# A change to a kernel

A Trainium2 kernel in raw Bass. Each change is traced through the code before it is run; then its result is given, and at the end why.

## The inputs

The reference program's inputs, by name, type and shape:

~~~text
x: float32 [32, 128, 128]
ctx_1024: float32 [32, 128, 128]
L0_xattn_Wq: float32 [128, 128]
L0_xattn_Wk: float32 [128, 128]
L0_xattn_Wv: float32 [128, 128]
L0_xattn_gru_wih: float32 [384, 128]
L0_xattn_gru_whh: float32 [384, 128]
L0_xattn_gru_bih: float32 [384]
L0_xattn_gru_bhh: float32 [384]
L0_xattn_slot_norm_w: float32 [128]
L0_xattn_input_norm_w: float32 [128]
L0_ffn_Wg: float32 [128, 8]
L0_ffn_W1: float32 [8, 128, 512]
L0_ffn_b1: float32 [8, 512]
L0_ffn_W2: float32 [8, 512, 128]
L0_ffn_b2: float32 [8, 128]
~~~

## The kernel

This version passes the check below. Parts that the changes do not touch are left out, as marked.

~~~python
from contextlib import ExitStack
import concourse.bass as bass
from concourse import mybir
F32 = mybir.dt.float32
BF16 = mybir.dt.bfloat16
U32 = mybir.dt.uint32
I32 = mybir.dt.int32
ALU = mybir.AluOpType
ACT = mybir.ActivationFunctionType
AX = mybir.AxisListType
P = 128
def xattn_moe_kernel(nc, x, ctx, proj, gru, columns, Wg, W1, b1, W2, b2, out):
    B, S, D = x.shape
    E, _, F = W1.shape
    TOP = 2
    T = B * S
    CAP = 2 * TOP * T // E
    NTOK = T // P
    GB = 4
    NG = B // GB
    LANES = 4
    ROUNDS = NG // LANES
    ITERS = 3
    GW = GB * S
    FC = F // P
    TILES = TOP * T // P + E - 1
    NJ = TILES + TILES % 2
    SCALE = float(D) ** -0.5
    QS = CAP // P
    INVALID = 16384.0
    ln_dram = nc.dram_tensor("ln_rows", [T, D], F32, kind="Internal").ap()
    y_dram = nc.dram_tensor("expert_rows", [TOP * T, D], F32, kind="Internal").ap()
    bias_dram = nc.dram_tensor("bias_parts", [3, E * D], BF16, kind="Internal").ap()
# ... lines 34 to 36 left out
    with ExitStack() as stack:
        def sb(name, shape, dt=F32):
            return stack.enter_context(nc.sbuf_tensor(name, shape, dt))
        def psum(name):
            return stack.enter_context(nc.psum_tensor(name, [P, 512], F32))
        def sem(name):
            return stack.enter_context(nc.semaphore(name))
        def lane_sems(name):
            return [sem(f"{name}{l}") for l in range(LANES)]
        ident = sb("ident", [P, P])
        ones_col = sb("ones_col", [P, 1])
        ones_bf = sb("ones_bf", [P, P], BF16)
        before = sb("before", [P, P], BF16)
        zeros = sb("zeros", [P, 2048])
        neg_half = sb("neg_half", [P, GB])
        proj_in = sb("proj_in", [P, 3, D])
        gru_in = sb("gru_in", [P, 2, 3, D])
# ... lines 54 to 96 left out
        NP = TOP * NTOK
        iota_i = sb("iota_i", [P, P], I32)
        iota_f = sb("iota_f", [P, P])
        row_i = sb("row_i", [P, 1], I32)
        row_f = sb("row_f", [P, 1])
        steps128 = sb("steps128", [P, QS])
        restart = sb("restart", [P, E, NTOK])
        at = sb("at", [P, TOP, NTOK])
        mask = sb("mask", [P, TOP, E, NTOK], BF16)
        upto = sb("upto", [P, TOP, E, NTOK])
        place = sb("place", [P, TOP, E, NTOK])
        pos = sb("pos", [P, TOP, NTOK])
        keep = sb("keep", [P, TOP, NTOK])
        filled = sb("filled", [P, E])
        compare = sb("compare", [P, NP, QS])
        tiles_of = sb("tiles_of", [P, E])
        tile_end = sb("tile_end", [P, E])
        tile_base = sb("tile_base", [P, E])
        base_of = sb("base_of", [P, TOP, NTOK])
        depth = sb("depth", [P, TOP, NTOK])
        in_tile = sb("in_tile", [P, NP])
        which = sb("which", [P, NP])
        hot_row = [sb(f"hot_row{b}", [P, 8, P], BF16) for b in range(2)]
        hot_tile = [sb(f"hot_tile{b}", [P, 8, NJ], BF16) for b in range(2)]
        hot_value = [sb(f"hot_value{b}", [P, 8, 2 * NJ], BF16) for b in range(2)]
        zero_bf = sb("zero_bf", [P, 2 * NJ], BF16)
        rows_f = sb("rows_f", [P, NJ])
        rows_g = sb("rows_g", [P, NJ])
        rows_e = sb("rows_e", [P, NJ])
        to_rows = sb("to_rows", [P, NJ], U32)
# ... lines 127 to 129 left out
        tile_expert = sb("tile_expert", [1, NJ], I32)
# ... lines 131 to 135 left out
        RB = 4
# ... lines 137 to 143 left out
        bank_rz, bank_last, bank_hn, bank_xn = (psum(f"bank_{n}") for n in ("rz", "last", "hn", "xn"))
        bank_rows = lane_bank[2:4]
        bank_out = lane_bank[0:2]
        bank_hid = [bank_rz, bank_last]
        s_ident, s_const = sem("ident_set"), sem("const_set")
        s_wload, s_gload, s_wmoe, s_bload = sem("w_loaded"), sem("gru_w_loaded"), sem("moe_w_loaded"), sem("bias_loaded")
        s_wp, s_we = sem("w_product"), sem("w_evacuated")
        s_bcol = sem("bias_columns")
        s_bpart, s_bstore, s_brow, s_bzero = (sem("bias_part"), sem("bias_parts_stored"),
                                             sem("bias_rows_loaded"), sem("bias_rows_zeroed"))
        s_yzero = sem("y_zeroed")
        s_iota, s_iotaf = sem("iotas"), sem("iotas_float")
        s_route, s_mask, s_count = sem("routing_step"), sem("mask"), sem("counts")
        s_hot, s_hott, s_hotuse, s_table, s_texp = sem("one_hots"), sem("tile_one_hots"), sem("one_hots_used"), sem("table"), sem("tile_expert")
        s_shift, s_gexp = sem("logits_shifted"), sem("gate_exps")
        s_gate = sem("gates_step")
        s_go = sem("rows_may_move")
        s_fcol, s_tcol = sem("from_column"), sem("to_column")
        s_rows = [sem(f"rows_gathered{b}") for b in range(RB)]
# ... lines 163 to 193 left out
        def nth(l, n):
            return LANES * n + l + 1
        def wait_h(eng, l, n):
            if n % ITERS == 0:
                eng.wait_ge(s_h0, nth(l, n // ITERS))
            else:
                eng.wait_ge(s_h, nth(l, n - 1))
        ITER = ["score", "attend", "gates", "update"]
        CYCLE = len(ITER) * ITERS + 1
        LEAD_IN = 3
        SLOTS = LEAD_IN + CYCLE * ROUNDS + LANES
# ... lines 205 to 226 left out
        def at_slot(slot):
            return {stage: lrn for (t, stage), lrn in plan.items() if t == slot}
        def num(q, w):
            return q * RB + w
        def turn_of(q, w):
            return q + w // RB
        def wait_pos(eng, s, value):
            if not isinstance(value, int) or value > 0:
                eng.wait_ge(s, value)
        LEAD = 4
        def run_tiles(eng, step):
            last_q = (TILES - 1 - LEAD) // RB
            def plain(j):
                step(j // RB, j % RB, lambda k: 0 <= j + k < TILES)
            for j in range(RB):
                plain(j)
            with eng.Fori(1, last_q) as q:
                for w in range(RB):
                    step(q, w, lambda k: True)
            for j in range(RB * last_q, TILES + 1):
                plain(j)
        def group(t, g):
            return t[:, GB * g:GB * g + GB, :]
        def product_of(l, b):
            at = (D + 1) * (b % 3)
            return (lane_bank[l] if b < 3 else bank_last)[:, at:at + D + 1]
        block = stack.enter_context(nc.Block())
        @block.sync
        def _(sp):
# ... lines 256 to 271 left out
            sp.wait_ge(s_bstore, 48)
            sp.wait_ge(s_bzero, 1)
            sp.dma_start(b_rows[0:3, :], bias_dram).then_inc(s_brow, 16)
            sp.wait_ge(s_const, 1)
            ROWS_AT_ONCE = P * (2048 // D)
            for k in range(TOP * T // ROWS_AT_ONCE):
                sp.dma_start(y_dram[k * ROWS_AT_ONCE:(k + 1) * ROWS_AT_ONCE, :].rearrange("(p n) d -> p (n d)", p=P),
                             zeros[:, :]).then_inc(s_yzero, 16)
            for slot in range(SLOTS):
                now = at_slot(slot)
                if "route" in now:
# ... lines 283 to 292 left out
                        sp.dma_start(group(x2, g), x_g[g]).then_inc(s_xload[l], 16)
            for b in range(RB):
                sp.wait_ge(s_back[b], 16 * len(range(b, TILES, RB)))
            sp.wait_ge(s_yzero, 16 * (TOP * T // ROWS_AT_ONCE))
            y_c = y_dram.rearrange("(c k b s) d -> c k s b d", c=TOP, b=GB, s=P)
            out_g = out.rearrange("(g b) s d -> g s b d", b=GB)
            def load_results(k):
                if k >= LANES:
                    sp.wait_ge(s_both, k - LANES + 1)
                sp.dma_start(v[k % LANES][:, :, 0:D], y_c[0, k]).then_inc(s_yload[k % LANES], 16)
                sp.dma_start(c_in[k % LANES][:, :, :], y_c[1, k]).then_inc(s_yload[k % LANES], 16)
# ... lines 304 to 312 left out
        def _(pe):
            pe.wait_ge(s_wload, 32)
            pe.matmul(bank_rz[:, 0:P], proj_in[:, 0, :], proj_in[:, 1, :], start=True, stop=True).then_inc(s_wp, 1)
            pe.wait_ge(s_ident, 2)
            def turn(bank, src):
                for b in range(GB):
                    last = pe.transpose(bank[:, b * P:(b + 1) * P], src[:, b, :], ident[:, :])
                return last
            def turn_context(l, r):
                pe.wait_ge(s_cn, nth(l, r))
                if r:
                    pe.wait_ge(s_uTe, nth(l, ITERS * r - 1))
                turn(lane_bank[l], work[l]).then_inc(s_cT, 1)
            def turn_x(l, r):
                pe.wait_ge(s_xn_, nth(l, r))
                if r:
                    pe.wait_ge(s_x2, nth(l, r - 1))
                    turn(lane_bank[l], work[l]).then_inc(s_xT, 1)
                else:
                    if l:
                        pe.wait_ge(s_h0, l)
                    turn(bank_hn, uT[l]).then_inc(s_xT, 1)
            def project_kq(l, r, _):
                pe.wait_ge(s_cTe, nth(l, r))
                pe.wait_ge(s_we, 3)
                pe.matmul(lane_bank[l][:, :], wkq[:, :], prob[l][:, :, :], start=True, stop=True)\
                    .then_inc(s_kq, 1)
            for slot in range(SLOTS):
# ... lines 341 to 439 left out
                if gates:
                    l, _, n = gates
                    if l or n:
                        pe.wait_ge(s_npre, nth(l, n) - 1)
                    pe.matmul(bank_xn[:, :], wihT[:, 2, :], uT[l][:, :, :], start=True, stop=True)\
                        .then_inc(s_XN, 1)
            pe.wait_ge(s_const, 3)
            for c in range(TOP):
                pe.wait_ge(s_mask, c + 1)
                pe.matmul(bank_hid[c][:, 0:E * NTOK], before[:, :], mask[:, c], start=True, stop=True)
                pe.matmul(bank_hid[c][:, E * NTOK:2 * E * NTOK], ones_bf[:, :], mask[:, c],
                          start=True, stop=True).then_inc(s_count, 1)
            table = bank_hn[:, 0:2 * NJ]
            pe.wait_ge(s_iotaf, 5)
            pe.matmul(table, zero_bf[:, 0:P], zero_bf[:, :], start=True, stop=False).then_inc(s_hotuse, 2)
            with pe.Fori(0, NP // 16) as q:
                for b in range(2):
                    pe.wait_ge(s_hot, 2 * q + b + 1)
                    for i in range(8):
                        last = pe.matmul(table, hot_row[b][:, i, :], hot_value[b][:, i, :],
                                         start=False, stop=False)
                    last.then_inc(s_hotuse, 1)
            pe.matmul(table, zero_bf[:, 0:P], zero_bf[:, :], start=False, stop=True).then_inc(s_table, 1)
            pe.wait_ge(s_brow, 16)
            pe.wait_ge(s_texp, 1)
            def turn_rows(q, w):
                pe.wait_ge(s_rows[w % RB], 16 * (turn_of(q, w) + 1))
                wait_pos(pe, s_xe, num(q, w) - 1)
                pe.transpose(bank_rows[w % 2][:, 0:P], rows[w % RB][:, :], ident[:, :]).then_inc(s_xp, 1)
            def first_layer(q, w):
                pe.wait_ge(s_w1, num(q, w) + 1)
                pe.wait_ge(s_xe, num(q, w) + 1)
                wait_pos(pe, s_ge, num(q, w) - 1)
                for c in range(FC):
                    last = pe.matmul(bank_hid[w % 2][:, c * P:(c + 1) * P], w1_now[w % 2][:, c * P:(c + 1) * P],
                                     rowsT[w % 2][:, :], start=True, stop=True)
                last.then_inc(s_hp, 1)
            def second_layer(q, w):
                e = pe.value_load(tile_expert[0:1, bass.ds(num(q, w), 1)], min_val=0, max_val=E - 1)
                pe.wait_ge(s_ge, num(q, w) + 1)
                wait_pos(pe, s_ye, num(q, w) - 1)
                pe.matmul(bank_out[w % 2][:, 0:D], ones_bf[:, :], b_rows[:, bass.ds(e * D, D)],
                          start=True, stop=False)
                for c in range(FC):
                    last = pe.matmul(bank_out[w % 2][:, 0:D], hiddenT[w % 2][:, c, :],
                                     w2_flat[:, bass.ds(e * F + c * D, D)], start=False, stop=(c == FC - 1))
                last.then_inc(s_yp, 1)
# ... lines 487 to 489 left out
            def pe_step(q, w, has):
                if has(1):
                    first_layer(q, w + 1)
                if has(2):
                    turn_rows(q, w + 2)
                if has(0):
                    second_layer(q, w)
# ... lines 497 to 499 left out
            def copy_context(l, r):
                act.wait_ge(s_cT, nth(l, r))
                act.activation(prob[l][:, :, :], lane_bank[l][:, :], ACT.Copy).then_inc(s_cTe, 1)
            def copy_x(l, r):
                act.wait_ge(s_xT, nth(l, r))
                act.activation(hT[l][:, :, :], (lane_bank[l] if r else bank_hn)[:, :], ACT.Copy).then_inc(s_h0, 1)
            def copy_kq(l, r, _):
                act.wait_ge(s_kq, nth(l, r))
                act.wait_ge(s_bcol, 3)
                act.activation(kq[l][:, :, :], lane_bank[l][:, :], ACT.Copy, scale=slot_scale[:, :])\
                    .then_inc(s_kqe, 1)
# ... lines 511 to 580 left out
            def copy_rows(q, w):
                act.wait_ge(s_xp, num(q, w) + 1)
                wait_pos(act, s_hp, num(q, w) - 1)
                act.activation(rowsT[w % 2][:, :], bank_rows[w % 2][:, 0:P], ACT.Copy).then_inc(s_xe, 1)
            def gelu(q, w):
                act.wait_ge(s_hp, num(q, w) + 1)
                wait_pos(act, s_yp, num(q, w) - 1)
                for c in range(FC):
                    last = act.activation(hiddenT[w % 2][:, c, :], bank_hid[w % 2][:, c * P:(c + 1) * P], ACT.Gelu,
                                          bias=w1_now[w % 2][:, F + c:F + c + 1])
                last.then_inc(s_ge, 1)
            copy_rows(0, 0)
            copy_rows(0, 1)
            def act_step(q, w, has):
                if has(0):
                    gelu(q, w)
                if has(2):
                    copy_rows(q, w + 2)
            run_tiles(act, act_step)
        @block.vector
        def _(dve):
            def spread(column):
                return column[:, :].unsqueeze(2).to_broadcast([P, GB, P])
            def bank3(bank):
                return bank[:, :].rearrange("p (b s) -> p b s", b=GB)
            def first3(l):
                return lane_bank[l][:, 0:3 * (D + 1)].rearrange("p (b d) -> p b d", b=3)
            dve.wait_ge(s_wload, 32)
            dve.tensor_tensor(bias_rz[:, :], col_in[:, 0:2], col_in[:, 3:5], ALU.add).then_inc(s_we, 1)
            dve.wait_ge(s_we, 1)
            dve.tensor_scalar(bias_rz[:, :], bias_rz[:, :], 0.5, None, ALU.mult).then_inc(s_bcol, 1)
            dve.tensor_scalar(bias_hn[:, :], col_in[:, 5:6], 0.5, None, ALU.mult).then_inc(s_bcol, 1)
            dve.tensor_scalar(slot_scale[:, :], col_in[:, 6:7], SCALE, None, ALU.mult).then_inc(s_bcol, 1)
            dve.tensor_scalar(wvT[:, :], proj_in[:, 2, :], col_in[:, 7:8], None, ALU.mult).then_inc(s_we, 1)
            dve.wait_ge(s_wp, 1)
            dve.tensor_scalar(wkq[:, :], bank_rz[:, 0:P], col_in[:, 7:8], None, ALU.mult).then_inc(s_we, 1)
            dve.wait_ge(s_gload, 16)
            dve.tensor_scalar(whhT[:, 2, :], whhT[:, 2, :], 0.5, None, ALU.mult).then_inc(s_we, 1)
            def bias_parts():
                dve.wait_ge(s_bload, 16)
                dve.tensor_copy(b_parts[:, 0, :], b_in[:, :]).then_inc(s_bpart, 1)
                dve.wait_ge(s_bpart, 1)
                dve.tensor_tensor(b_rest[:, 0, :], b_in[:, :], b_parts[:, 0, :], ALU.subtract).then_inc(s_bpart, 1)
                dve.wait_ge(s_bpart, 2)
                dve.tensor_copy(b_parts[:, 1, :], b_rest[:, 0, :]).then_inc(s_bpart, 1)
                dve.wait_ge(s_bpart, 3)
                dve.tensor_tensor(b_rest[:, 1, :], b_rest[:, 0, :], b_parts[:, 1, :], ALU.subtract)\
                    .then_inc(s_bpart, 1)
                dve.wait_ge(s_bpart, 4)
                dve.tensor_copy(b_parts[:, 2, :], b_rest[:, 1, :]).then_inc(s_bpart, 1)
            def moments_of(g, l, times, st, mo, ve):
                for b in range(GB):
                    last = dve.bn_stats(stats[l][:, b, :], x2[:, GB * g + b, :])
                last.then_inc(st, 1)
                dve.wait_ge(st, times)
                for b in range(GB):
                    last = dve.bn_aggr(moments[l][:, b, :], stats[l][:, b, :])
                last.then_inc(mo, 1)
                dve.wait_ge(mo, times)
                dve.tensor_scalar(rstd[l][:, :], moments[l][:, :, 1], 1e-5, None, ALU.add).then_inc(ve, 1)
            def normed(g, l, to, done):
                for b in range(GB):
                    last = dve.tensor_scalar(to[:, b, :], x2[:, GB * g + b, :], moments[l][:, b, 0:1],
                                             rstd[l][:, b:b + 1], ALU.subtract, ALU.mult)
                last.then_inc(done, 1)
            def norm_x2(l, r, _):
                dve.wait_ge(s_frs, nth(l, r))
                dve.wait_ge(s_uT, nth(l, ITERS * (r + 1) + (-1 if r + 1 == ROUNDS else 1)))
                normed(LANES * r + l, l, work[l], s_fln)
            def mean_square(l, r, _):
                dve.wait_ge(s_csq, nth(l, r))
                dve.tensor_scalar(crms[l][:, :], csum[l][:, :], 1.0 / D, 1e-6, ALU.mult, ALU.add)\
                    .then_inc(s_cms, 1)
            def measure_x(l, r, _):
                dve.wait_ge(s_xload[l], 16 * (r + 1))
                moments_of(LANES * r + l, l, nth(l, r), s_xst, s_xmo, s_xve)
            def norm_x(l, r, _):
                dve.wait_ge(s_xrs, nth(l, r))
                if r:
                    dve.wait_ge(s_cT, nth(l, r))
                normed(LANES * r + l, l, work[l] if r else uT[l], s_xn_)
# ... lines 662 to 676 left out
            for slot in range(SLOTS):
# ... lines 678 to 686 left out
                if attend:
                    l, _, n = attend
                    dve.wait_ge(s_exp, nth(l, n))
                    dve.tensor_reduce(zsum[l][:, :], prob[l][:, :, :], AX.X, ALU.add).then_inc(s_zs, 1)
                    dve.wait_ge(s_zs, nth(l, n))
                    dve.reciprocal(zinv[l][:, :], zsum[l][:, :]).then_inc(s_zi, 1)
# ... lines 693 to 752 left out
                if score:
                    l, _, n = score
                    dve.wait_ge(s_scT, nth(l, n))
                    dve.tensor_reduce(peak[l][:, :], bank3(lane_bank[l]), AX.X, ALU.max).then_inc(s_pk, 1)
                    dve.wait_ge(s_pk, nth(l, n))
                    dve.tensor_tensor(prob[l][:, :, :], bank3(lane_bank[l]), spread(peak[l]), ALU.subtract)\
# ... lines 759 to 773 left out
            def link(ins):
                steps[0] += 1
                ins.then_inc(s_route, 1)
                dve.wait_ge(s_route, steps[0])
            def per_token(t):
                return t.unsqueeze(1).to_broadcast([P, E, NTOK])
            def per_expert(t):
                return t.unsqueeze(2).to_broadcast([P, E, NTOK])
            dve.wait_ge(s_topi, NG)
            dve.wait_ge(s_iotaf, 5)
            for c in range(TOP):
                link(dve.tensor_copy(at[:, c, :], top8_at[:, :, c]))
            for c in range(TOP):
                dve.tensor_tensor(mask[:, c], per_token(at[:, c, :]), per_expert(iota_f[:, 0:E]), ALU.is_equal)\
                    .then_inc(s_mask, 1)
            dve.tensor_tensor(exps[:, :, :], logits[:, :, :], top8[:, :, 0:1].to_broadcast([P, NTOK, E]),
                              ALU.subtract).then_inc(s_shift, 1)
            dve.tensor_tensor(exp2[:, :], top8[:, :, 1], top8[:, :, 0], ALU.subtract).then_inc(s_shift, 1)
            dve.wait_ge(s_mask, 2)
            for c in range(TOP):
                in_tile_count = bank_hid[c][:, 0:E * NTOK].rearrange("p (e t) -> p e t", e=E)
                total = bank_hid[c][:, E * NTOK:2 * E * NTOK]
                flat = upto[:, c].rearrange("p e t -> p (e t)")
                dve.wait_ge(s_count, c + 1)
                link(dve.tensor_tensor_scan(flat, restart[:, :, :].rearrange("p e t -> p (e t)"), total, 0.0,
                                            ALU.mult, ALU.add))
                link(dve.tensor_tensor(place[:, c], upto[:, c], total.rearrange("p (e t) -> p e t", e=E),
                                       ALU.subtract))
                link(dve.tensor_tensor(place[:, c], place[:, c], in_tile_count, ALU.add))
                if c:
                    link(dve.tensor_tensor(place[:, c], place[:, c], per_expert(upto[:, 0, :, NTOK - 1]), ALU.add))
                link(dve.tensor_tensor(place[:, c], place[:, c], mask[:, c], ALU.mult))
                link(dve.tensor_reduce(pos[:, c, :], place[:, c].rearrange("p e t -> p t e"), AX.X, ALU.add))
            link(dve.tensor_scalar(keep[:, :, :], pos[:, :, :], float(CAP), None, ALU.is_lt))
            link(dve.tensor_scalar(pos[:, :, :], pos[:, :, :], float(CAP - 1), None, ALU.min))
            link(dve.tensor_tensor(filled[:, :], upto[:, 0, :, NTOK - 1], upto[:, 1, :, NTOK - 1], ALU.add))
            link(dve.tensor_scalar(filled[:, :], filled[:, :], float(CAP), None, ALU.min))
            link(dve.tensor_tensor(compare[:, 0:E, :], filled[:, :].unsqueeze(2).to_broadcast([P, E, QS]),
                                   steps128[:, :].unsqueeze(1).to_broadcast([P, E, QS]), ALU.is_gt))
            link(dve.tensor_reduce(tiles_of[:, :], compare[:, 0:E, :], AX.X, ALU.add))
            link(dve.tensor_tensor_scan(tile_end[:, :], restart[:, 0, 1:1 + E], tiles_of[:, :], 0.0,
                                        ALU.mult, ALU.add))
            link(dve.tensor_tensor(tile_base[:, :], tile_end[:, :], tiles_of[:, :], ALU.subtract))
            for c in range(TOP):
                link(dve.tensor_tensor(place[:, c], mask[:, c], per_expert(tile_base[:, :]), ALU.mult))
                link(dve.tensor_reduce(base_of[:, c, :], place[:, c].rearrange("p e t -> p t e"), AX.X, ALU.add))
            pos_f = pos[:, :, :].rearrange("p c t -> p (c t)")
            depth_f = depth[:, :, :].rearrange("p c t -> p (c t)")
            link(dve.tensor_tensor(compare[:, :, :], pos_f.unsqueeze(2).to_broadcast([P, NP, QS]),
                                   steps128[:, :].unsqueeze(1).to_broadcast([P, NP, QS]), ALU.is_ge))
            link(dve.tensor_reduce(depth_f, compare[:, :, :], AX.X, ALU.add))
            link(dve.scalar_tensor_tensor(in_tile[:, :], depth_f, -float(P), pos_f, ALU.mult, ALU.add))
            link(dve.tensor_scalar(in_tile[:, :], in_tile[:, :], float(P), None, ALU.add))
            link(dve.tensor_tensor(which[:, :], depth_f, base_of[:, :, :].rearrange("p c t -> p (c t)"), ALU.add))
            link(dve.tensor_scalar(pos[:, :, :], keep[:, :, :], -1000.0, 999.0, ALU.mult, ALU.add))
            link(dve.tensor_tensor(which[:, :], which[:, :], pos_f, ALU.add))
            with dve.Fori(0, NP // 16) as q:
                for b in range(2):
                    pairs = bass.ds(16 * q + 8 * b, 8)
                    dve.wait_ge(s_hotuse, 2 * q + b + 1)
                    dve.tensor_tensor(hot_row[b][:, :, :], in_tile[:, pairs].unsqueeze(2).to_broadcast([P, 8, P]),
                                      iota_f[:, :].unsqueeze(1).to_broadcast([P, 8, P]), ALU.is_equal)
                    dve.tensor_tensor(hot_tile[b][:, :, :], which[:, pairs].unsqueeze(2).to_broadcast([P, 8, NJ]),
                                      iota_f[:, 0:NJ].unsqueeze(1).to_broadcast([P, 8, NJ]), ALU.is_equal)\
                        .then_inc(s_hott, 1)
                    dve.wait_ge(s_hott, 2 * q + b + 1)
                    dve.tensor_tensor(hot_value[b][:, :, 0:NJ], hot_tile[b][:, :, :],
                                      iota_f[:, bass.ds(16 * q + 8 * b + 1, 8)].unsqueeze(2)
                                      .to_broadcast([P, 8, NJ]), ALU.mult)
                    dve.tensor_scalar(hot_value[b][:, :, NJ:2 * NJ], hot_tile[b][:, :, :], row_f[:, :], None,
                                      ALU.mult).then_inc(s_hot, 1)
            dve.tensor_tensor(ended[:, :, :], tile_end[0:1, :].unsqueeze(1).to_broadcast([1, NJ, E]),
                              iota_f[0:1, 0:NJ].unsqueeze(2).to_broadcast([1, NJ, E]), ALU.is_le)\
                .then_inc(s_gate, 1)
            dve.wait_ge(s_gate, 1)
            dve.tensor_reduce(tile_expert_f[:, :], ended[:, :, :], AX.X, ALU.add).then_inc(s_gate, 1)
            dve.wait_ge(s_gate, 2)
            dve.tensor_scalar(tile_expert[:, :], tile_expert_f[:, :], float(E - 1), None, ALU.min)\
                .then_inc(s_texp, 1)
            table_tile, table_row = bank_hn[:, 0:NJ], bank_hn[:, NJ:2 * NJ]
            dve.wait_ge(s_table, 1)
            link(dve.tensor_scalar(rows_f[:, :], table_tile, float(P), -float(P), ALU.mult, ALU.add))
            link(dve.tensor_tensor(rows_f[:, :], rows_f[:, :], table_row, ALU.add))
# ... lines 857 to 861 left out
            def from_column(q, w):
                if not (isinstance(q, int) and turn_of(q, w) == 0):
                    dve.wait_ge(s_rows[w % RB], 16 * turn_of(q, w))
                dve.tensor_copy(from_col[w % RB][:, :], from_rows[:, bass.ds(num(q, w), 1)]).then_inc(s_fcol, 1)
            def to_column(q, w):
                if not (isinstance(q, int) and turn_of(q, w) == 0):
                    dve.wait_ge(s_back[w % RB], 16 * turn_of(q, w))
                dve.tensor_copy(to_col[w % RB][:, :], to_rows[:, bass.ds(num(q, w), 1)]).then_inc(s_tcol, 1)
            def copy_w1(q, w):
                e = dve.value_load(tile_expert[0:1, bass.ds(num(q, w), 1)], min_val=0, max_val=E - 1)
                wait_pos(dve, s_ge, num(q, w) - 1)
                wait_pos(dve, s_hp, num(q, w) - 1)
                dve.tensor_copy(w1_now[w % 2][:, :], w1_flat[:, bass.ds(e * (F + FC), F + FC)]).then_inc(s_w1, 1)
            def copy_results(q, w):
                dve.wait_ge(s_yp, num(q, w) + 1)
                dve.tensor_copy(results[w % RB][:, :], bank_out[w % 2][:, 0:D]).then_inc(s_ye, 1)
            for j in range(LEAD):
                from_column(0, j)
            dve.wait_ge(s_texp, 1)
            for j in range(2):
                copy_w1(0, j)
            dve.wait_ge(s_gexp, 2)
            gsteps = [2]
            def glink(ins):
                gsteps[0] += 1
                ins.then_inc(s_gate, 1)
                dve.wait_ge(s_gate, gsteps[0])
# ... lines 889 to 896 left out
            def dve_step(q, w, has):
                if has(LEAD):
                    from_column(q, w + LEAD)
                if has(2):
                    copy_w1(q, w + 2)
                if has(0):
                    to_column(q, w)
                    copy_results(q, w)
# ... lines 905 to 916 left out
        def _(pool):
# ... lines 918 to 922 left out
            pool.wait_ge(s_ident, 1)
            pool.affine_select(out=ident[:, :], in_=ident[:, :], compare_op=ALU.not_equal, fill=1.0, base=0,
                               pattern=[[-1, P]], channel_multiplier=1).then_inc(s_ident, 1)
            pool.memset(zeros[:, :], 0.0).then_inc(s_const, 1)
            pool.memset(b_rows[:, :], 0.0).then_inc(s_bzero, 1)
            pool.memset(ones_bf[:, :], 1.0).then_inc(s_const, 1)
            pool.wait_ge(s_const, 2)
            pool.affine_select(out=before[:, :], in_=ones_bf[:, :], compare_op=ALU.is_gt, fill=0.0, base=0,
                               pattern=[[1, P]], channel_multiplier=-1).then_inc(s_const, 1)
            pool.iota(iota_i[:, :], [[1, P]], base=0, channel_multiplier=0).then_inc(s_iota, 1)
            pool.iota(row_i[:, :], [[1, 1]], base=0, channel_multiplier=1).then_inc(s_iota, 1)
            pool.memset(restart[:, :, :], 1.0).then_inc(s_iota, 1)
            pool.memset(zero_bf[:, :], 0.0).then_inc(s_iotaf, 1)
            pool.wait_ge(s_iota, 3)
            pool.tensor_copy(iota_f[:, :], iota_i[:, :]).then_inc(s_iotaf, 1)
            pool.tensor_copy(row_f[:, :], row_i[:, :]).then_inc(s_iotaf, 1)
            pool.memset(restart[:, :, 0:1], 0.0).then_inc(s_iotaf, 1)
            pool.wait_ge(s_iotaf, 4)
            pool.tensor_scalar(steps128[:, :], iota_f[:, 0:QS], float(P), None, ALU.mult).then_inc(s_iotaf, 1)
            def inverse_root(column, ready, done, times):
                pool.wait_ge(ready, times)
                pool.tensor_tensor(column[:, :], column[:, :], neg_half[:, :], ALU.pow).then_inc(done, 1)
# ... lines 945 to 969 left out
                if "weigh" in now:
                    l, r, _ = now["weigh"]
                    inverse_root(rstd[l], s_fve, s_frs, nth(l, r))
            for l in range(LANES):
                pool.wait_ge(s_fst_[l], 16 * ROUNDS)
            pool.wait_ge(s_yzero, 16 * (TOP * T // (P * (2048 // D))))
            def gather(q, w):
                pool.wait_ge(s_fcol, num(q, w) + 1)
                wait_pos(pool, s_xp, num(q, w) - RB + 1)
                pool.sem_inc(s_go, 1)
                pool.indirect_dma_start(rows[w % RB][:, :], None, ln_dram,
                                        bass.IndirectOffsetOnAxis(ap=from_col[w % RB][:, 0:1], axis=0))\
                    .then_inc(s_rows[w % RB], 16)
            def scatter(q, w):
                pool.wait_ge(s_tcol, num(q, w) + 1)
                pool.wait_ge(s_ye, num(q, w) + 1)
                pool.sem_inc(s_go, 1)
                pool.indirect_dma_start(y_dram, bass.IndirectOffsetOnAxis(ap=to_col[w % RB][:, 0:1], axis=0),
                                        results[w % RB][:, :], None, bounds_check=TOP * T - 1, oob_is_err=False)\
                    .then_inc(s_back[w % RB], 16)
            for j in range(LEAD):
                gather(0, j)
            def pool_step(q, w, has):
                if has(LEAD):
                    gather(q, w + LEAD)
                if has(0):
                    scatter(q, w)
            run_tiles(pool, pool_step)
def kernel(**inputs):
# ... lines 999 to 1005 left out
    D = w["Wq"].shape[0]
    def turned(m):
        return m.reshape(3, D, D).transpose(2, 0, 1)
# ... lines 1009 to 1016 left out
    for name, a in laid_out.items():
        a = _np.ascontiguousarray(a)
        arrays[f"in_{name}"] = a
        args.append(nc.dram_tensor(f"in_{name}", a.shape, _mybir.dt.from_np(a.dtype), kind="ExternalInput").ap())
    out = nc.dram_tensor("out_0", tuple(inputs["x"].shape), F32, kind="ExternalOutput").ap()
# ... lines 1022 to 1025 left out
~~~

## The check

Each version is built for the chip and then run in the instruction-level simulator with its race detector on. The run must end, and the outputs must be finite and agree with the reference within bounds. A version can fail by a data race, a semaphore race, a deadlock, NaN or inf, wrong values, a read of memory that it has not written, or a refusal by the build. The simulator fills memory that was never written with NaN and refuses most reads of bytes that still belong to an earlier tile.

## Change 1, to the kernel above

~~~diff
--- before.py
+++ after.py
@@ -26,7 +26,7 @@
     TILES = TOP * T // P + E - 1
     NJ = TILES + TILES % 2
     SCALE = float(D) ** -0.5
-    QS = CAP // P
+    LOG_P = P.bit_length() - 1
     INVALID = 16384.0
     ln_dram = nc.dram_tensor("ln_rows", [T, D], F32, kind="Internal").ap()
     y_dram = nc.dram_tensor("expert_rows", [TOP * T, D], F32, kind="Internal").ap()
@@ -47,7 +47,6 @@
         ones_col = sb("ones_col", [P, 1])
         ones_bf = sb("ones_bf", [P, P], BF16)
         before = sb("before", [P, P], BF16)
-        zeros = sb("zeros", [P, 2048])
         neg_half = sb("neg_half", [P, GB])
         proj_in = sb("proj_in", [P, 3, D])
         gru_in = sb("gru_in", [P, 2, 3, D])
@@ -99,25 +98,29 @@
         iota_f = sb("iota_f", [P, P])
         row_i = sb("row_i", [P, 1], I32)
         row_f = sb("row_f", [P, 1])
-        steps128 = sb("steps128", [P, QS])
         restart = sb("restart", [P, E, NTOK])
         at = sb("at", [P, TOP, NTOK])
         mask = sb("mask", [P, TOP, E, NTOK], BF16)
-        upto = sb("upto", [P, TOP, E, NTOK])
-        place = sb("place", [P, TOP, E, NTOK])
+        either = sb("either", [P, E, NTOK], BF16)
+        upto = sb("upto", [P, E, NTOK])
+        place = sb("place", [P, E, NTOK])
+        picked = sb("picked", [P, TOP, E, NTOK])
         pos = sb("pos", [P, TOP, NTOK])
-        keep = sb("keep", [P, TOP, NTOK])
-        filled = sb("filled", [P, E])
-        compare = sb("compare", [P, NP, QS])
+        pos_i = sb("pos_i", [P, NP], I32)
+        depth_i = sb("depth_i", [P, NP], I32)
+        depth = sb("depth", [P, NP])
+        in_tile_i = sb("in_tile_i", [P, NP], I32)
+        in_tile = sb("in_tile", [P, NP])
+        tiles_i = sb("tiles_i", [P, E], I32)
         tiles_of = sb("tiles_of", [P, E])
         tile_end = sb("tile_end", [P, E])
         tile_base = sb("tile_base", [P, E])
         base_of = sb("base_of", [P, TOP, NTOK])
-        depth = sb("depth", [P, TOP, NTOK])
-        in_tile = sb("in_tile", [P, NP])
         which = sb("which", [P, NP])
+        upto_first = sb("upto_first", [P, E, NTOK])
+        place_c = sb("place_c", [P, TOP, E, NTOK])
+        keep = sb("keep", [P, TOP, NTOK])
         hot_row = [sb(f"hot_row{b}", [P, 8, P], BF16) for b in range(2)]
-        hot_tile = [sb(f"hot_tile{b}", [P, 8, NJ], BF16) for b in range(2)]
         hot_value = [sb(f"hot_value{b}", [P, 8, 2 * NJ], BF16) for b in range(2)]
         zero_bf = sb("zero_bf", [P, 2 * NJ], BF16)
         rows_f = sb("rows_f", [P, NJ])
@@ -151,10 +154,10 @@
         s_bcol = sem("bias_columns")
         s_bpart, s_bstore, s_brow, s_bzero = (sem("bias_part"), sem("bias_parts_stored"),
                                              sem("bias_rows_loaded"), sem("bias_rows_zeroed"))
-        s_yzero = sem("y_zeroed")
         s_iota, s_iotaf = sem("iotas"), sem("iotas_float")
         s_route, s_mask, s_count = sem("routing_step"), sem("mask"), sem("counts")
-        s_hot, s_hott, s_hotuse, s_table, s_texp = sem("one_hots"), sem("tile_one_hots"), sem("one_hots_used"), sem("table"), sem("tile_expert")
+        s_intile, s_hot, s_hotrow, s_hotuse, s_table, s_texp = (
+            sem(n) for n in ("row_in_tile", "tile_one_hots", "row_one_hots", "one_hots_used", "table", "tile_expert"))
         s_shift, s_gexp = sem("logits_shifted"), sem("gate_exps")
         s_gate = sem("gates_step")
         s_go = sem("rows_may_move")
@@ -272,11 +275,6 @@
             sp.wait_ge(s_bstore, 48)
             sp.wait_ge(s_bzero, 1)
             sp.dma_start(b_rows[0:3, :], bias_dram).then_inc(s_brow, 16)
-            sp.wait_ge(s_const, 1)
-            ROWS_AT_ONCE = P * (2048 // D)
-            for k in range(TOP * T // ROWS_AT_ONCE):
-                sp.dma_start(y_dram[k * ROWS_AT_ONCE:(k + 1) * ROWS_AT_ONCE, :].rearrange("(p n) d -> p (n d)", p=P),
-                             zeros[:, :]).then_inc(s_yzero, 16)
             for slot in range(SLOTS):
                 now = at_slot(slot)
                 if "route" in now:
@@ -293,7 +291,6 @@
                         sp.dma_start(group(x2, g), x_g[g]).then_inc(s_xload[l], 16)
             for b in range(RB):
                 sp.wait_ge(s_back[b], 16 * len(range(b, TILES, RB)))
-            sp.wait_ge(s_yzero, 16 * (TOP * T // ROWS_AT_ONCE))
             y_c = y_dram.rearrange("(c k b s) d -> c k s b d", c=TOP, b=GB, s=P)
             out_g = out.rearrange("(g b) s d -> g s b d", b=GB)
             def load_results(k):
@@ -443,18 +440,19 @@
                         pe.wait_ge(s_npre, nth(l, n) - 1)
                     pe.matmul(bank_xn[:, :], wihT[:, 2, :], uT[l][:, :, :], start=True, stop=True)\
                         .then_inc(s_XN, 1)
-            pe.wait_ge(s_const, 3)
-            for c in range(TOP):
-                pe.wait_ge(s_mask, c + 1)
-                pe.matmul(bank_hid[c][:, 0:E * NTOK], before[:, :], mask[:, c], start=True, stop=True)
-                pe.matmul(bank_hid[c][:, E * NTOK:2 * E * NTOK], ones_bf[:, :], mask[:, c],
+            pe.wait_ge(s_const, 2)
+            pe.wait_ge(s_mask, 3)
+            for counted, bank in ((either, bank_hid[0]), (mask[:, 0], bank_xn)):
+                pe.matmul(bank[:, 0:E * NTOK], before[:, :], counted[:, :, :], start=True, stop=True)
+                pe.matmul(bank[:, E * NTOK:2 * E * NTOK], ones_bf[:, :], counted[:, :, :],
                           start=True, stop=True).then_inc(s_count, 1)
             table = bank_hn[:, 0:2 * NJ]
-            pe.wait_ge(s_iotaf, 5)
+            pe.wait_ge(s_iotaf, 4)
             pe.matmul(table, zero_bf[:, 0:P], zero_bf[:, :], start=True, stop=False).then_inc(s_hotuse, 2)
             with pe.Fori(0, NP // 16) as q:
                 for b in range(2):
                     pe.wait_ge(s_hot, 2 * q + b + 1)
+                    pe.wait_ge(s_hotrow, 2 * q + b + 1)
                     for i in range(8):
                         last = pe.matmul(table, hot_row[b][:, i, :], hot_value[b][:, i, :],
                                          start=False, stop=False)
@@ -780,68 +778,54 @@
             def per_expert(t):
                 return t.unsqueeze(2).to_broadcast([P, E, NTOK])
             dve.wait_ge(s_topi, NG)
-            dve.wait_ge(s_iotaf, 5)
+            dve.wait_ge(s_iotaf, 4)
             for c in range(TOP):
                 link(dve.tensor_copy(at[:, c, :], top8_at[:, :, c]))
             for c in range(TOP):
                 dve.tensor_tensor(mask[:, c], per_token(at[:, c, :]), per_expert(iota_f[:, 0:E]), ALU.is_equal)\
                     .then_inc(s_mask, 1)
+            dve.wait_ge(s_mask, 2)
+            dve.tensor_tensor(either[:, :, :], mask[:, 0], mask[:, 1], ALU.add).then_inc(s_mask, 1)
             dve.tensor_tensor(exps[:, :, :], logits[:, :, :], top8[:, :, 0:1].to_broadcast([P, NTOK, E]),
                               ALU.subtract).then_inc(s_shift, 1)
             dve.tensor_tensor(exp2[:, :], top8[:, :, 1], top8[:, :, 0], ALU.subtract).then_inc(s_shift, 1)
-            dve.wait_ge(s_mask, 2)
-            for c in range(TOP):
-                in_tile_count = bank_hid[c][:, 0:E * NTOK].rearrange("p (e t) -> p e t", e=E)
-                total = bank_hid[c][:, E * NTOK:2 * E * NTOK]
-                flat = upto[:, c].rearrange("p e t -> p (e t)")
-                dve.wait_ge(s_count, c + 1)
-                link(dve.tensor_tensor_scan(flat, restart[:, :, :].rearrange("p e t -> p (e t)"), total, 0.0,
+            def places(to, running, bank):
+                in_tile_count = bank[:, 0:E * NTOK].rearrange("p (e t) -> p e t", e=E)
+                total = bank[:, E * NTOK:2 * E * NTOK]
+                link(dve.tensor_tensor_scan(running.rearrange("p e t -> p (e t)"),
+                                            restart[:, :, :].rearrange("p e t -> p (e t)"), total, 0.0,
                                             ALU.mult, ALU.add))
-                link(dve.tensor_tensor(place[:, c], upto[:, c], total.rearrange("p (e t) -> p e t", e=E),
-                                       ALU.subtract))
-                link(dve.tensor_tensor(place[:, c], place[:, c], in_tile_count, ALU.add))
-                if c:
-                    link(dve.tensor_tensor(place[:, c], place[:, c], per_expert(upto[:, 0, :, NTOK - 1]), ALU.add))
-                link(dve.tensor_tensor(place[:, c], place[:, c], mask[:, c], ALU.mult))
-                link(dve.tensor_reduce(pos[:, c, :], place[:, c].rearrange("p e t -> p t e"), AX.X, ALU.add))
-            link(dve.tensor_scalar(keep[:, :, :], pos[:, :, :], float(CAP), None, ALU.is_lt))
-            link(dve.tensor_scalar(pos[:, :, :], pos[:, :, :], float(CAP - 1), None, ALU.min))
-            link(dve.tensor_tensor(filled[:, :], upto[:, 0, :, NTOK - 1], upto[:, 1, :, NTOK - 1], ALU.add))
-            link(dve.tensor_scalar(filled[:, :], filled[:, :], float(CAP), None, ALU.min))
-            link(dve.tensor_tensor(compare[:, 0:E, :], filled[:, :].unsqueeze(2).to_broadcast([P, E, QS]),
-                                   steps128[:, :].unsqueeze(1).to_broadcast([P, E, QS]), ALU.is_gt))
-            link(dve.tensor_reduce(tiles_of[:, :], compare[:, 0:E, :], AX.X, ALU.add))
+                link(dve.tensor_tensor(to, running, total.rearrange("p (e t) -> p e t", e=E), ALU.subtract))
+                link(dve.tensor_tensor(to, to, in_tile_count, ALU.add))
+            def pick(to, of):
+                link(dve.tensor_tensor(picked[:, :, :, :], of, mask[:, :, :, :], ALU.mult))
+                link(dve.tensor_reduce(to, picked[:, :, :, :].rearrange("p c e t -> p c t e"), AX.X, ALU.add))
+            dve.wait_ge(s_count, 1)
+            places(place[:, :, :], upto[:, :, :], bank_hid[0])
+            pick(pos[:, :, :], place[:, :, :].unsqueeze(1).to_broadcast([P, TOP, E, NTOK]))
+            link(dve.tensor_copy(pos_i[:, :], pos[:, :, :].rearrange("p c t -> p (c t)")))
+            link(dve.tensor_scalar(in_tile_i[:, :], pos_i[:, :], P - 1, None, ALU.bitwise_and))
+            dve.tensor_copy(in_tile[:, :], in_tile_i[:, :]).then_inc(s_intile, 1)
+            link(dve.tensor_scalar(depth_i[:, :], pos_i[:, :], LOG_P, None, ALU.arith_shift_right))
+            link(dve.tensor_copy(depth[:, :], depth_i[:, :]))
+            link(dve.tensor_scalar(tiles_i[:, :], upto[:, :, NTOK - 1], float(P - 1), None, ALU.add))
+            link(dve.tensor_scalar(tiles_i[:, :], tiles_i[:, :], LOG_P, None, ALU.arith_shift_right))
+            link(dve.tensor_copy(tiles_of[:, :], tiles_i[:, :]))
             link(dve.tensor_tensor_scan(tile_end[:, :], restart[:, 0, 1:1 + E], tiles_of[:, :], 0.0,
                                         ALU.mult, ALU.add))
             link(dve.tensor_tensor(tile_base[:, :], tile_end[:, :], tiles_of[:, :], ALU.subtract))
-            for c in range(TOP):
-                link(dve.tensor_tensor(place[:, c], mask[:, c], per_expert(tile_base[:, :]), ALU.mult))
-                link(dve.tensor_reduce(base_of[:, c, :], place[:, c].rearrange("p e t -> p t e"), AX.X, ALU.add))
-            pos_f = pos[:, :, :].rearrange("p c t -> p (c t)")
-            depth_f = depth[:, :, :].rearrange("p c t -> p (c t)")
-            link(dve.tensor_tensor(compare[:, :, :], pos_f.unsqueeze(2).to_broadcast([P, NP, QS]),
-                                   steps128[:, :].unsqueeze(1).to_broadcast([P, NP, QS]), ALU.is_ge))
-            link(dve.tensor_reduce(depth_f, compare[:, :, :], AX.X, ALU.add))
-            link(dve.scalar_tensor_tensor(in_tile[:, :], depth_f, -float(P), pos_f, ALU.mult, ALU.add))
-            link(dve.tensor_scalar(in_tile[:, :], in_tile[:, :], float(P), None, ALU.add))
-            link(dve.tensor_tensor(which[:, :], depth_f, base_of[:, :, :].rearrange("p c t -> p (c t)"), ALU.add))
-            link(dve.tensor_scalar(pos[:, :, :], keep[:, :, :], -1000.0, 999.0, ALU.mult, ALU.add))
-            link(dve.tensor_tensor(which[:, :], which[:, :], pos_f, ALU.add))
+            pick(base_of[:, :, :], tile_base[:, :].unsqueeze(1).unsqueeze(3).to_broadcast([P, TOP, E, NTOK]))
+            link(dve.tensor_tensor(which[:, :], depth[:, :], base_of[:, :, :].rearrange("p c t -> p (c t)"), ALU.add))
             with dve.Fori(0, NP // 16) as q:
                 for b in range(2):
-                    pairs = bass.ds(16 * q + 8 * b, 8)
                     dve.wait_ge(s_hotuse, 2 * q + b + 1)
-                    dve.tensor_tensor(hot_row[b][:, :, :], in_tile[:, pairs].unsqueeze(2).to_broadcast([P, 8, P]),
-                                      iota_f[:, :].unsqueeze(1).to_broadcast([P, 8, P]), ALU.is_equal)
-                    dve.tensor_tensor(hot_tile[b][:, :, :], which[:, pairs].unsqueeze(2).to_broadcast([P, 8, NJ]),
-                                      iota_f[:, 0:NJ].unsqueeze(1).to_broadcast([P, 8, NJ]), ALU.is_equal)\
-                        .then_inc(s_hott, 1)
-                    dve.wait_ge(s_hott, 2 * q + b + 1)
-                    dve.tensor_tensor(hot_value[b][:, :, 0:NJ], hot_tile[b][:, :, :],
-                                      iota_f[:, bass.ds(16 * q + 8 * b + 1, 8)].unsqueeze(2)
-                                      .to_broadcast([P, 8, NJ]), ALU.mult)
-                    dve.tensor_scalar(hot_value[b][:, :, NJ:2 * NJ], hot_tile[b][:, :, :], row_f[:, :], None,
-                                      ALU.mult).then_inc(s_hot, 1)
+                    for i in range(8):
+                        of_pair = which[:, bass.ds(16 * q + 8 * b + i, 1)]
+                        dve.tensor_scalar(hot_value[b][:, i, 0:NJ], iota_f[:, 0:NJ], of_pair,
+                                          iota_f[:, bass.ds(16 * q + 8 * b + i + 1, 1)], ALU.is_equal, ALU.mult)
+                        last = dve.tensor_scalar(hot_value[b][:, i, NJ:2 * NJ], iota_f[:, 0:NJ], of_pair,
+                                                 row_f[:, :], ALU.is_equal, ALU.mult)
+                    last.then_inc(s_hot, 1)
             dve.tensor_tensor(ended[:, :, :], tile_end[0:1, :].unsqueeze(1).to_broadcast([1, NJ, E]),
                               iota_f[0:1, 0:NJ].unsqueeze(2).to_broadcast([1, NJ, E]), ALU.is_le)\
                 .then_inc(s_gate, 1)
@@ -880,6 +864,12 @@
             dve.wait_ge(s_texp, 1)
             for j in range(2):
                 copy_w1(0, j)
+            dve.wait_ge(s_count, 2)
+            places(place_c[:, 0], upto_first[:, :, :], bank_xn)
+            link(dve.tensor_tensor(place_c[:, 1], place[:, :, :], place_c[:, 0], ALU.subtract))
+            link(dve.tensor_tensor(place_c[:, 1], place_c[:, 1], per_expert(upto_first[:, :, NTOK - 1]), ALU.add))
+            pick(pos[:, :, :], place_c[:, :, :, :])
+            link(dve.tensor_scalar(keep[:, :, :], pos[:, :, :], float(CAP), None, ALU.is_lt))
             dve.wait_ge(s_gexp, 2)
             gsteps = [2]
             def glink(ins):
@@ -923,10 +913,9 @@
             pool.wait_ge(s_ident, 1)
             pool.affine_select(out=ident[:, :], in_=ident[:, :], compare_op=ALU.not_equal, fill=1.0, base=0,
                                pattern=[[-1, P]], channel_multiplier=1).then_inc(s_ident, 1)
-            pool.memset(zeros[:, :], 0.0).then_inc(s_const, 1)
             pool.memset(b_rows[:, :], 0.0).then_inc(s_bzero, 1)
             pool.memset(ones_bf[:, :], 1.0).then_inc(s_const, 1)
-            pool.wait_ge(s_const, 2)
+            pool.wait_ge(s_const, 1)
             pool.affine_select(out=before[:, :], in_=ones_bf[:, :], compare_op=ALU.is_gt, fill=0.0, base=0,
                                pattern=[[1, P]], channel_multiplier=-1).then_inc(s_const, 1)
             pool.iota(iota_i[:, :], [[1, P]], base=0, channel_multiplier=0).then_inc(s_iota, 1)
@@ -938,7 +927,6 @@
             pool.tensor_copy(row_f[:, :], row_i[:, :]).then_inc(s_iotaf, 1)
             pool.memset(restart[:, :, 0:1], 0.0).then_inc(s_iotaf, 1)
             pool.wait_ge(s_iotaf, 4)
-            pool.tensor_scalar(steps128[:, :], iota_f[:, 0:QS], float(P), None, ALU.mult).then_inc(s_iotaf, 1)
             def inverse_root(column, ready, done, times):
                 pool.wait_ge(ready, times)
                 pool.tensor_tensor(column[:, :], column[:, :], neg_half[:, :], ALU.pow).then_inc(done, 1)
@@ -970,9 +958,15 @@
                 if "weigh" in now:
                     l, r, _ = now["weigh"]
                     inverse_root(rstd[l], s_fve, s_frs, nth(l, r))
+            pool.wait_ge(s_intile, 1)
+            for k in range(NP // 8):
+                pool.wait_ge(s_hotuse, k + 1)
+                for i in range(8):
+                    last = pool.tensor_scalar(hot_row[k % 2][:, i, :], iota_f[:, :],
+                                              in_tile[:, 8 * k + i:8 * k + i + 1], None, ALU.is_equal)
+                last.then_inc(s_hotrow, 1)
             for l in range(LANES):
                 pool.wait_ge(s_fst_[l], 16 * ROUNDS)
-            pool.wait_ge(s_yzero, 16 * (TOP * T // (P * (2048 // D))))
             def gather(q, w):
                 pool.wait_ge(s_fcol, num(q, w) + 1)
                 wait_pos(pool, s_xp, num(q, w) - RB + 1)
~~~

### Trace

1. The diff, in order.
 - `QS` goes, `LOG_P` (7) comes. `zeros` goes.
 - `steps128`, `filled`, `compare` and `hot_tile` go. `upto` and `place` lose TOP. `either`, `picked`, `pos_i`, `depth_i`, `in_tile_i`, `tiles_i`, `upto_first` and `place_c` come.
 - Semaphores: `s_yzero` and `s_hott` go, `s_intile` and `s_hotrow` come.
 - SP: zeroing of `y_dram` and its wait go.
 - PE: counts from `either` into `bank_hid[0]` and from `mask[:, 0]` into `bank_xn`; waits become `s_const` 2, `s_mask` 3, `s_iotaf` 4, plus `s_hotrow`.
 - DVE: positions by integer ops, `hot_value` by 16 `tensor_scalar` per batch, `keep` after `copy_w1`.
 - Pool: `zeros` and `steps128` go; it builds `hot_row`.

2. Constants. `s_const` is raised by `ones_bf` (1) and `before` (2). Pool waits 1 before reading `ones_bf`; PE waits 2. The old wait of 2 matched `zeros` and `ones_bf`, so the printed count drops by exactly one. `s_iotaf`: `zero_bf`, `iota_f`, `row_f`, `restart[:, :, 0:1]` make 4, and no fifth remains. Waits of 4 need all four increments.

3. Does a removed wait protect something else? SP's `s_const` 1 covered `zeros` only. The `s_yzero` waits on SP and Pool ordered the zero fill against scatter and final loads; with no fill, SP still waits on every `s_back[b]` before `load_results`. Ordering closes.

4. Is every row of `y_dram` written without the fill? The old `which` got 999 for a kept pair times -1000, so dropped pairs missed the table. The new `which = depth + base_of` has no drop. Tiles per expert are (count + 127) >> 7, and the sum over E is at most (TOP*T + 127E)/128, below TOP*T/P + E, so at most `TILES`. Every pair has a place, every pair is scattered. Each row is stored once.

5. Do dropped pairs still count as zero? Their results are now finite expert outputs, so the gate must carry `keep`. `keep` is computed directly before `dve.wait_ge(s_gexp, 2)`; the `glink` lines that would consume it are left out and the diff does not alter them. The printed lines do not decide this. No printed line after it reads `keep`, so a use in the gates is its only purpose.

6. Positions. `before` is 1 where column exceeds partition, so `in_tile_count` counts strictly earlier partitions. The scan with `restart` gives inclusive sums per expert; minus `total` plus the count gives the exclusive place. The two choices of a token name different experts, so `either` is 0 or 1, exact in BF16, and places within an expert are distinct. With pos 300: 300 & 127 = 44, 300 >> 7 = 2. With count 0: 127 >> 7 = 0 tiles; 128 gives 255 >> 7 = 1; 129 gives 2. Correct.

7. Operand forms. Bit operations take int32 in and out with integer immediates; raw-bit mode gives a raw immediate, as the Trainium skill's page on DVE scalar operands states. The add to `tiles_i` reads fp32 and produces whole numbers. `pick` uses three free dimensions (TOP, E, NTOK), three per operand, as that page's `s3s3d3_tt` layout allows. The scan, the subtraction and the add in `places` each read one PSUM tensor, so the one-PSUM-input rule holds.

8. `keep` values. `place_c[:, 0]` is the first-choice place; `place - place_c[:, 0]` is the count of earlier second choices, plus `upto_first[:, :, NTOK - 1]`, the first-choice total. That equals the old `place[:, 1]` before the mask. `place` is no longer overwritten, and `picked` and `pos` are rewritten only after `link` waits on their readers. `keep` comes out as before.

9. Is `bank_xn` free when PE writes counts? Its last writers are the gates' matmuls; `s_npre` marks their reading. The updated x2 of each lane goes through the norm to routing, and DVE passes `wait_ge(s_topi, NG)` before the masks; PE waits `s_mask` 3. Thus old readers are ordered by data. Nothing printed later writes `bank_xn`: rows and outputs use lane banks, hidden uses `bank_rz` and `bank_last`, the table `bank_hn`. DVE reads `bank_hid[0]` after `s_count` 1 while PE may write `bank_xn`, a different bank. `first_layer` overwrites `bank_hid[0]` only after `s_w1`, which DVE raises after those reads. No collision.

10. `either` is written with the third `s_mask` increment, after DVE waits 2; PE waits 3. No different increments can meet that wait.

11. One-hot pipeline, k = 2q + b. PE's opening matmul raises `s_hotuse` to 2.
 - k=0: Pool and DVE wait 1, fill buffer 0.
 - k=1: wait 2, fill buffer 1.
 - k=2: wait 3, met when PE finished batch 0 and its last matmul incremented; buffer 0 is reused safely.
 - Last k = NP/8 - 1 waits NP/8, met after batch k-2.
 PE waits both `s_hot` and `s_hotrow` at k+1. Matmuls complete in program order, so the increment on `last` covers all eight. NP//8 equals 2*(NP//16) because the passing table loop must cover all pairs. Balanced.

12. Could Pool's earlier position in the queue hang? Its loop waits `s_intile`, raised on DVE after `s_count` 1, which PE raises after `s_mask` 3; none needs a gather. The `s_fst_` waits come later. DVE's `s_count` 2 wait is already met by PE before the table. No cycle.

13. Pool reads: `in_tile` is covered by `s_intile`, attached to its write; `iota_f` is covered by Pool's own `s_iotaf` 4 wait. All operands are SBUF; is_equal against a [P, 1] scalar stays per partition.

14. `hot_value`: (iota == which) * (pair + 1), and the same times `row_f`. Both scalars are fp32, meeting the equal-dtype rule. Integer values fit BF16 as before. Is a register-held scalar offset accepted? The Trainium skill does not say it is barred, and the code already slices with `bass.ds` inside this loop. `which` is linked before; only the last of sixteen raises `s_hot`, on a strict FIFO engine per the Trainium skill's tensor page.

15. Space: 8 KiB of `zeros` plus `compare` and `hot_tile` leave, against a few E*NTOK arrays; growth does not threaten.

16. Forecast: no printed fault on any schedule. The riskiest new access is the write of `bank_xn`, closed by `s_mask` 3 behind `s_topi`. What remains open is the unseen use of `keep` in the gates and the dynamic pointer scalars. A pass is expected.

Verdict before the run: it passes the check (chance of passing: 79 in 100).

### Result

The version passed the check.

## Why change 1 passed

A near version failed with a data race:

~~~text
PsumBankConflict: PSUM bank conflict (core 0): PE WRITE(bank_last) and the earlier DVE READ(bank_last) both use PSUM bank 5, partitions 0-31, and nothing orders them: the earlier instruction is DVE instruction #848 and engine PE is only synchronized with DVE instructions through #845.
Prior Instruction I-4420 : DVE TensorTensor wait:S[routing_step]>=28 out=[dt.float32@picked_set:[[512, 128], [1, 256]]] in=[dt.float32@picked_set:[[512, 128], [1, 256]], dt.float32@bank_last_set:[[512, 128], [1, 256]]] op=AluOpType.add  update:S[routing_step]++1
[cut]
~~~

From that version to this one:

~~~diff
--- before.py
+++ after.py
@@ -118,5 +118,6 @@
         base_of = sb("base_of", [P, TOP, NTOK])
         which = sb("which", [P, NP])
-        upto_c = sb("upto_c", [P, TOP, E, NTOK])
+        upto_first = sb("upto_first", [P, E, NTOK])
+        place_c = sb("place_c", [P, TOP, E, NTOK])
         keep = sb("keep", [P, TOP, NTOK])
         hot_row = [sb(f"hot_row{b}", [P, 8, P], BF16) for b in range(2)]
@@ -441,7 +442,6 @@
                         .then_inc(s_XN, 1)
             pe.wait_ge(s_const, 2)
-            for k, (counted, bank) in enumerate(((either, bank_hid[0]), (mask[:, 0], bank_hid[1]), (mask[:, 1], bank_xn))):
-                if k == 0:
-                    pe.wait_ge(s_mask, 3)
+            pe.wait_ge(s_mask, 3)
+            for counted, bank in ((either, bank_hid[0]), (mask[:, 0], bank_xn)):
                 pe.matmul(bank[:, 0:E * NTOK], before[:, :], counted[:, :, :], start=True, stop=True)
                 pe.matmul(bank[:, E * NTOK:2 * E * NTOK], ones_bf[:, :], counted[:, :, :],
@@ -865,9 +865,9 @@
             for j in range(2):
                 copy_w1(0, j)
-            for c, bank in enumerate((bank_hid[1], bank_xn)):
-                dve.wait_ge(s_count, 2 + c)
-                places(picked[:, c], upto_c[:, c], bank)
-            link(dve.tensor_tensor(picked[:, 1], picked[:, 1], per_expert(upto_c[:, 0, :, NTOK - 1]), ALU.add))
-            pick(pos[:, :, :], picked[:, :, :, :])
+            dve.wait_ge(s_count, 2)
+            places(place_c[:, 0], upto_first[:, :, :], bank_xn)
+            link(dve.tensor_tensor(place_c[:, 1], place[:, :, :], place_c[:, 0], ALU.subtract))
+            link(dve.tensor_tensor(place_c[:, 1], place_c[:, 1], per_expert(upto_first[:, :, NTOK - 1]), ALU.add))
+            pick(pos[:, :, :], place_c[:, :, :, :])
             link(dve.tensor_scalar(keep[:, :, :], pos[:, :, :], float(CAP), None, ALU.is_lt))
             dve.wait_ge(s_gexp, 2)
~~~

The easiest place to break is the late reading of the second count. DVE computes `keep` after `copy_w1(0, j)`, and those copies raise `s_w1`. For the first two tiles PE's `first_layer` waits only on `s_w1` and `s_xe`, neither of which follows the late reads, then writes `bank_hid[w % 2]`. A bank read that late must therefore not be `bank_rz` or `bank_last`.

The line that keeps it right is `for counted, bank in ((either, bank_hid[0]), (mask[:, 0], bank_xn))`. `bank_hid[0]` is read before the copies. `bank_xn` is read after them, but no printed later line writes it: the table uses `bank_hn`, and rows and outputs use lane banks.

The near version counted `mask[:, 0]` into `bank_hid[1]`, which is `bank_last`, and read it after the copies. The message names that read: DVE #848, an add of `picked` and `bank_last`, which is the third instruction of `places`. PE was synchronized only through #845. That is likely `copy_w1(0, 1)`, three instructions earlier, and the PE write is likely `first_layer(0, 1)`; the message names neither.

The deciding rule, that PE and DVE may not use one bank and quadrant unordered, stands in the message and on the skill's PSUM page.

The trace in hindsight. The forecast was right. Step 9 decided it: `first_layer` overwrites `bank_hid[0]` only after `s_w1`, raised after the early reads, and nothing printed later writes `bank_xn`. It did not spell out that the `bank_xn` reads follow the copies.

No step's conclusion proves false here. Step 4 misstates the old code on the way to its own: `keep` times -1000 plus 999 added -1 to a kept pair and 999 to a dropped one, and only the dropped pairs missed the table. The recounts hold: `s_const` 2, `s_iotaf` 4, a last `s_hotuse` wait of NP/8 met after batch k-2, and at most `TILES` tiles.

Step 5 left `keep` in the gates to unseen lines, and step 9's freeing of `bank_xn` leaned on unseen routing lines. Step 14 left open the register-held scalar offset. The pass shows only that none of these made the build or the simulator's run fail for these inputs; nothing is settled for the chip.

To carry over. When a PSUM read is moved past a semaphore increment that frees another engine to write, check that the bank read is not one of those that engine writes next.
